# A change to a kernel

A Trainium2 kernel in raw Bass. Each change is traced through the code before it is run; then its result is given, and at the end why.

## The kernel

This version passes the check below. Parts that the changes do not touch are left out, as marked.

~~~python
from contextlib import ExitStack
import numpy as np
import concourse.bass as bass
from concourse import mybir
ALU = mybir.AluOpType
ACT = mybir.ActivationFunctionType
AX = mybir.AxisListType
RMAX = bass.bass_isa.ReduceOp.max
F32 = mybir.dt.float32
F16 = mybir.dt.float16
I32 = mybir.dt.int32
U32 = mybir.dt.uint32
U8 = mybir.dt.uint8
P = 128
N = 12500
D = 256
NE = 200000
NX = 8
# ... lines 19 to 24 left out
QT = 4
# ... lines 26 to 36 left out
SLOTS = QN * -(-CAP // QN)
SG = SLOTS // QN
ROW = D + 12
# ... lines 40 to 58 left out
def wait_count(engine, sem, value, register, step=1):
    if isinstance(value, int):
        engine.wait_ge(sem, value)
    else:
        engine.wait_ge(sem, register)
# ... lines 64 to 68 left out
def at(q, n=1):
    return bass.ds(q * n, n)
def kernel_program(nc, x, src, dst, src_tail, dst_tail, eps, W1, b1, W2, b2, gamma, beta, gate_w, gate_b,
# ... lines 72 to 74 left out
    with ExitStack() as whole:
# ... lines 76 to 80 left out
        with ExitStack() as gnn:
# ... lines 82 to 84 left out
            src_all = hold("src_all", [P, EP], I32)
            dst_all = hold("dst_all", [P, EP], F32)
            ctl = hold("ctl", [P, NG + 1], I32)
# ... lines 88 to 101 left out
def stage_norm(nc, x, src, dst, src_tail, dst_tail, eps, W1, b1, W2, b2, gamma, beta, table,
               ident, onesf, epsc, nodes, src_all, dst_all, ctl, base, iota, W1s, W2s, b1s, b2s, gam, bet):
    with ExitStack() as ctx:
        def sb(name, shape, dt):
            return ctx.enter_context(nc.sbuf_tensor(name, shape, dt))
        def sem(name):
            return ctx.enter_context(nc.semaphore(name))
# ... lines 109 to 118 left out
        dsti = sb("n_dsti", [P, EP], I32)
# ... lines 120 to 122 left out
        blki = sb("n_blki", [P, 2, NG], I32)
        blks = sb("n_blks", [P, 2, NG], I32)
        sfx = sb("n_sfx", [P, 2, NG + 128], F32)
        sfi = sb("n_sfi", [P, NG], I32)
        sfs = sb("n_sfs", [P, NG], I32)
        packed = sb("n_packed", [P, 2, NG], F32)
        s_x = [sem(f"n_x{j}") for j in range(R5)]
        s_tab = [sem(f"n_tab{j}") for j in range(R5)]
        s_pad, s_src, s_dst, s_w, s_eps = sem("n_pad"), sem("n_src"), sem("n_dst"), sem("n_w"), sem("n_eps_in")
        s_self, s_epsc, s_const, s_id = sem("n_self"), sem("n_epsc"), sem("n_const"), sem("n_id")
        s_stat, s_var, s_std, s_rst, s_xn = sem("n_stat"), sem("n_var"), sem("n_std"), sem("n_rst"), sem("n_xn")
        s_hi, s_term, s_lo = sem("n_hi"), sem("n_term"), sem("n_lo")
        s_ext, s_all, s_rng = sem("n_ext_s"), sem("n_all"), sem("n_rng")
        with nc.Block() as block:
            @block.sync
            def _(sp):
# ... lines 139 to 152 left out
                sp.dma_start(epsb[:, :], eps.unsqueeze(0).broadcast_to((P, 1))).then_inc(s_eps, 16)
# ... lines 154 to 175 left out
            def _(pool):
# ... lines 177 to 190 left out
                def term(q, j, rnd):
                    wait_count(pool, s_xn, q + 1, normed)
                    nc.gpsimd.tensor_tensor(nodes[:, at(q), :].rearrange("p a b -> p (a b)"),
                                            xin[:, j, :, :].rearrange("p t d -> p (t d)"),
                                            selfs[:, 0:1].broadcast_to((P, QT * D)), ALU.mult).then_inc(s_term, 1)
# ... lines 196 to 231 left out
            def _(dve):
                dve.wait_ge(s_eps, 16)
                nc.vector.tensor_scalar(selfs[:, :], epsb[:, :], 1.0, 1.0 / X_SCALE, ALU.add,
                                        ALU.mult).then_inc(s_self, 1)
# ... lines 236 to 248 left out
                def norm(q, j, rnd):
                    dve.wait_ge(s_std, q + 1)
                    nc.vector.reciprocal(rsl[:, j, :], sd[:, j, :]).then_inc(s_rst, 1)
                    dve.wait_ge(s_rst, q * 2 + 1)
                    nc.vector.scalar_tensor_tensor(out=off[:, j, :], in0=mv[:, j, :, 0], scalar=-1.0,
                                                   in1=rsl[:, j, :], op0=ALU.mult, op1=ALU.mult).then_inc(s_rst, 1)
# ... lines 255 to 258 left out
                def ranges(q, j, rnd):
                    if not isinstance(q, int):
                        return
                    if q == 3:
# ... lines 263 to 269 left out
                        nc.vector.tensor_scalar(ext[:, 0, :], low_of[:, :], -1.0, None, ALU.mult).then_inc(s_ext, 1)
                    if q == NQ - R5:
# ... lines 272 to 277 left out
                        nc.vector.tensor_scalar(blki[:, 0, :], allx[:, 0, :], -1.0, None, ALU.mult).then_inc(s_rng, 1)
# ... lines 279 to 289 left out
                        then(nc.vector.tensor_scalar(packed[:, 0, :], blks[:, 1, :], 128.0, 128.0, ALU.mult, ALU.add))
                        then(nc.vector.scalar_tensor_tensor(out=packed[:, 1, :], in0=sfs[:, :], scalar=16384.0,
                                                            in1=packed[:, 0, :], op0=ALU.mult, op1=ALU.add))
                        nc.vector.tensor_tensor(ctl[:, 0:NG], packed[:, 1, :], blks[:, 0, :], ALU.add)
                walk(dve, [(stat, 0), (norm, 1), (low, 2), (ranges, 0)], NQ, R5)
def stage_edges(nc, table, buf, ident, nodes, src_all, dst_all, ctl, base, iota, stats, W1s, W2s, b1s, b2s):
    with ExitStack() as ctx:
        def sb(name, shape, dt):
            return ctx.enter_context(nc.sbuf_tensor(name, shape, dt))
        def psum(name, shape, dt):
            return ctx.enter_context(nc.psum_tensor(name, shape, dt))
        def sem(name):
            return ctx.enter_context(nc.semaphore(name))
# ... lines 303 to 306 left out
        idx = sb("e_idx", [P, RG, GT], I32)
# ... lines 308 to 315 left out
        s_flush = sem("e_flush")
        s_free, s_zero, s_zeroed = sem("e_free"), sem("e_zero_s"), sem("e_zeroed")
        s_idx = [sem(f"e_idx{h}") for h in range(2)]
        s_got = [sem(f"e_got{r}") for r in range(RG)]
        s_hot, s_sum, s_add = sem("e_hot_s"), sem("e_sum"), sem("e_add")
        s_hrow, s_turn, s_hT, s_up, s_mid, s_down, s_h2 = (
            sem("e_hrow_s"), sem("e_turn"), sem("e_hT_s"), sem("e_up_s"), sem("e_mid_s"), sem("e_down_s"),
            sem("e_h2"))
        blocks_of = nodes[:, :, :].rearrange("p q (t d) -> p (q t) d", d=D)
        with nc.Block() as block:
# ... lines 326 to 347 left out
            def _(pool):
# ... lines 349 to 351 left out
                with pool.Fori(0, NG // RG):
                    for r in range(RG):
# ... lines 354 to 358 left out
                        for t in range(GT):
                            pool.indirect_dma_start(
                                got[:, r, t, :], None, table,
                                bass.IndirectOffsetOnAxis(ap=idx[:, r, t:t + 1], axis=0)).then_inc(s_got[r], 16)
# ... lines 363 to 449 left out
            def _(dve):
# ... lines 451 to 467 left out
                def add_sums(back, b):
                    place = dve.snap(place_of(back))
                    row = blocks_of[:, b, :].rearrange("p a d -> p (a d)")
                    return nc.vector.scalar_tensor_tensor(out=row, in0=sums[:, place, 0:D], scalar=1.0 / X_SCALE,
                                                          in1=row, op0=ALU.mult, op1=ALU.add)
# ... lines 473 to 483 left out
                with dve.Fori(0, NG // RG) as it:
                    for r in range(RG):
# ... lines 486 to 489 left out
                        with dve.Fori(first, end) as number:
                            place = dve.snap(place_of(0))
                            b, before = block_no(number), block_no(older)
                            nc.vector.scalar_tensor_tensor(
                                out=hot[:, place, :, :],
                                in0=dst_all[:, at(it * RG + r, GT)].unsqueeze(2).broadcast_to((P, GT, P)),
                                scalar=base[:, b], in1=iota[:, :].unsqueeze(1).broadcast_to((P, GT, P)),
# ... lines 497 to 503 left out
                        with dve.If(dve.snap(done) < whole):
# ... lines 505 to 517 left out
                            with dve.Fori(done, whole) as number:
                                q = quad(number)
                                dve.wait_ge(s_turn, q + 1)
                                nc.vector.tensor_scalar(hrow[:, :, :].rearrange("p t d -> p (t d)"),
                                                        nodes[:, at(q), :].rearrange("p a b -> p (a b)"),
                                                        1.0, None, ALU.mult).then_inc(s_hrow, 1)
# ... lines 524 to 531 left out
def stage_route(nc, x, gate_w, gate_b, buf, out, ident, onesf, epsc, nodes, stats, gam, bet):
    with ExitStack() as ctx:
        def sb(name, shape, dt):
            return ctx.enter_context(nc.sbuf_tensor(name, shape, dt))
        def psum(name, shape, dt):
            return ctx.enter_context(nc.psum_tensor(name, shape, dt))
        def sem(name):
            return ctx.enter_context(nc.semaphore(name))
# ... lines 540 to 551 left out
        row = sb("r_row", [P, R5, QT, ROW], F32)
# ... lines 553 to 570 left out
        slots = sb("r_slots", [P, R5, QT], I32)
# ... lines 572 to 575 left out
        s_gw, s_const, s_tri, s_rows, s_bn = sem("r_gw_s"), sem("r_const"), sem("r_tri_s"), sem("r_rows"), sem("r_bn")
        s_bnsd = sem("r_bnsd")
        s_x = [sem(f"r_x{j}") for j in range(R5)]
        s_out = [sem(f"r_out{j}") for j in range(R5)]
        s_scat = [sem(f"r_scat{j}") for j in range(R5)]
        s_hbn, s_turn, s_x2, s_var, s_std, s_rstd, s_xn, s_back, s_xT, s_logit = (
            sem("r_hbn_s"), sem("r_turn"), sem("r_x2_s"), sem("r_var"), sem("r_std"), sem("r_rstd"), sem("r_xn_s"),
            sem("r_back_s"), sem("r_xT_s"), sem("r_logit_s"))
        s_stat, s_hotv, s_hot, s_count, s_slotv, s_slot, s_node = (
            sem("r_stat"), sem("r_hotv"), sem("r_hot_s"), sem("r_count_s"), sem("r_slotv"), sem("r_slot_s"),
            sem("r_node_s"))
        with nc.Block() as block:
            @block.sync
            def _(sp):
                sp.dma_start(gw[:, :, :], gate_w.rearrange("(k p) e -> p k e", p=P)).then_inc(s_gw, 16)
                sp.dma_start(gb[:, :], gate_b.unsqueeze(0).broadcast_to((P, NX))).then_inc(s_gw, 16)
# ... lines 592 to 600 left out
                def store(q, j, rnd):
                    sp.wait_ge(s_x2, q + 1)
                    if isinstance(q, int) and q == NQ - 1:
                        sp.dma_start(out[q * QN:q * QN + P, :], row[:, j, 0, 0:D]).then_inc(s_out[j], 16)
                        sp.dma_start(out[q * QN + P:N, :], row[0:N - q * QN - P, j, 1, 0:D]).then_inc(s_out[j], 16)
                    else:
                        sp.dma_start(out[at(q, QN), :].rearrange("(t p) d -> p t d", p=P),
                                     row[:, j, :, 0:D]).then_inc(s_out[j], 16)
# ... lines 609 to 612 left out
            def _(pool):
                ready = counter(pool, "r_ready", R5 + 1)
                nc.gpsimd.memset(row[:, :, :, D + 3:D + 4], 0.0).then_inc(s_rows, 1)
# ... lines 616 to 622 left out
                bound = pool.to_reg(NX * SLOTS - 1)
                def scatter(q, j, rnd):
                    wait_count(pool, s_slot, q + 1, ready)
                    for t in range(QT):
                        pool.indirect_dma_start(
                            buf, bass.IndirectOffsetOnAxis(ap=slots[:, j, t:t + 1], axis=0), row[:, j, t, :], None,
                            bounds_check=bound, oob_is_err=False).then_inc(s_scat[j], 16)
                pool.wait_ge(s_rows, 1)
                walk(pool, [(scatter, 0)], NQ, R5)
                for j in range(R5):
                    pool.wait_ge(s_scat[j], 16 * QT * (NQ // R5))
# ... lines 634 to 673 left out
            def _(act):
# ... lines 675 to 685 left out
                def rows(q, j, rnd):
# ... lines 687 to 689 left out
                    for t in range(QT):
                        ins = nc.scalar.activation(xn[:, t, :], row[:, j, t, 0:D], ACT.Identity,
                                                   bias=row[:, j, t, D + 1:D + 2], scale=row[:, j, t, D:D + 1])
# ... lines 693 to 703 left out
            def _(dve):
# ... lines 705 to 708 left out
                nc.vector.reciprocal(bnr[:, :], bns[:, :]).then_inc(s_node, 1)
                dve.wait_ge(s_node, 1)
                nc.vector.tensor_tensor(scale[:, :], bnr[:, :], gam[:, :], ALU.mult).then_inc(s_node, 1)
                dve.wait_ge(s_node, 2)
                nc.vector.tensor_tensor(ms[:, :], bnv[:, :, 0], scale[:, :], ALU.mult).then_inc(s_node, 1)
# ... lines 714 to 719 left out
                def add(q, j, rnd):
# ... lines 721 to 725 left out
                    if not (isinstance(rnd, int) and rnd == 0):
                        dve.wait_ge(s_out[j], rnd * 16)
                        dve.wait_ge(s_scat[j], rnd * (16 * QT))
                    nc.vector.tensor_tensor(row[:, j, :, 0:D], turned[:, :, :], xin[:, j, :, :],
                                            ALU.add).then_inc(s_x2, 1)
                    dve.wait_ge(s_x2, q + 1)
                    for t in range(QT):
                        ins = nc.vector.bn_stats(st[:, j, t, :], row[:, j, t, 0:D])
# ... lines 734 to 738 left out
                def norm(q, j, rnd):
                    dve.wait_ge(s_std, q + 1)
                    nc.vector.reciprocal(row[:, j, :, D], sd[:, j, :]).then_inc(s_rstd, 1)
                    dve.wait_ge(s_rstd, q * 2 + 1)
                    nc.vector.scalar_tensor_tensor(out=row[:, j, :, D + 1], in0=mv[:, j, :, 0], scalar=-1.0,
                                                   in1=row[:, j, :, D], op0=ALU.mult, op1=ALU.mult
                                                   ).then_inc(s_rstd, 1)
                def pick(q, j, rnd):
                    CH = 10
                    def then(k, ins):
                        ins.then_inc(s_hotv, 1)
                        dve.wait_ge(s_hotv, q * CH + k)
                    dve.wait_ge(s_logit, q + 1)
                    if not (isinstance(q, int) and q == 0):
                        dve.wait_ge(s_count, q)
                    then(1, nc.vector.tensor_tensor(lg[:, :, :], logit[:, :, :],
                                                    gb[:, :].unsqueeze(1).broadcast_to((P, QT, NX)), ALU.add))
                    then(2, nc.vector.tensor_reduce(mx[:, :], lg[:, :, :], AX.X, ALU.max))
                    then(3, nc.vector.tensor_tensor(row[:, j, :, D + 4:ROW], lg[:, :, :],
                                                    mx[:, :].unsqueeze(2).broadcast_to((P, QT, NX)), ALU.subtract))
                    then(4, nc.vector.scalar_tensor_tensor(
                        out=cand[:, :, :], in0=row[:, j, :, D + 4:ROW], scalar=0.0,
                        in1=rev[:, :].unsqueeze(1).broadcast_to((P, QT, NX)), op0=ALU.is_ge, op1=ALU.mult))
                    then(5, nc.vector.tensor_reduce(best[:, :], cand[:, :, :], AX.X, ALU.max))
                    nc.vector.tensor_tensor(hot[:, :, :], rev[:, :].unsqueeze(1).broadcast_to((P, QT, NX)),
                                            best[:, :].unsqueeze(2).broadcast_to((P, QT, NX)),
                                            ALU.is_equal).then_inc(s_hotv, 1)
                    then(7, nc.vector.tensor_copy(seen[:, 0, :], seen[:, QT, :]))
                    for t in range(QT - 1):
                        then(8 + t, nc.vector.tensor_tensor(seen[:, t + 1, :], seen[:, t, :], hot[:, t, :], ALU.add))
                    nc.vector.tensor_tensor(seen[:, QT, :], seen[:, QT - 1, :], hot[:, QT - 1, :],
                                            ALU.add).then_inc(s_hot, 1)
                def place(q, j, rnd):
                    CH = 7
                    def then(k, ins):
                        ins.then_inc(s_slotv, 1)
                        dve.wait_ge(s_slotv, q * CH + k)
                    dve.wait_ge(s_count, q + 1)
                    dve.wait_ge(s_hot, q + 1)
                    then(1, nc.vector.tensor_tensor(mine[:, :, :], count[:, :, :], hot[:, :, :], ALU.mult))
                    then(2, nc.vector.tensor_reduce(pos[:, :], mine[:, :, :], AX.X, ALU.add))
                    then(3, nc.vector.scalar_tensor_tensor(out=slot[:, :], in0=best[:, :], scalar=-float(SLOTS),
                                                           in1=pos[:, :], op0=ALU.mult, op1=ALU.add))
                    nc.vector.tensor_scalar(over[:, :], pos[:, :], float(CAP), SKIP, ALU.is_gt,
                                            ALU.mult).then_inc(s_slotv, 1)
                    then(5, nc.vector.tensor_scalar(pad[:, :], node1[:, at(q, QT)], float(N), SKIP, ALU.is_gt,
                                                    ALU.mult))
                    nc.vector.tensor_scalar(row[:, j, :, D + 2], node1[:, at(q, QT)], 1.0, None,
                                            ALU.mult).then_inc(s_slotv, 1)
                    then(7, nc.vector.scalar_tensor_tensor(out=slot2[:, :], in0=slot[:, :],
                                                           scalar=float(NX * SLOTS - 1), in1=over[:, :],
                                                           op0=ALU.add, op1=ALU.add))
                    nc.vector.tensor_tensor(slots[:, j, :], slot2[:, :], pad[:, :], ALU.add).then_inc(s_slot, 1)
                walk(dve, [(place, 4), (add, 1), (pick, 3), (norm, 1)], NQ, R5)
def stage_experts(nc, buf, w1, xb1, w2, xb2, out, ident):
    with ExitStack() as ctx:
        def sb(name, shape, dt):
            return ctx.enter_context(nc.sbuf_tensor(name, shape, dt))
        def psum(name, shape, dt):
            return ctx.enter_context(nc.psum_tensor(name, shape, dt))
        def sem(name):
            return ctx.enter_context(nc.semaphore(name))
        NS = NX * SG
        R8 = 2 * SG
        RR = 4
        RW = R8
        MB = 4
        w1f = sb("x_w1f", [P, DK, F], F32)
        w2f = sb("x_w2f", [P, FC, D], F32)
        b1f = sb("x_b1f", [P, FC], F32)
        w1h = sb("x_w1h", [P, 2, DK, F], F16)
        w1l = sb("x_w1l", [P, 2, DK, F], F16)
        w2h = sb("x_w2h", [P, 2, FC, D], F16)
        w2l = sb("x_w2l", [P, 2, FC, D], F16)
        b1s = sb("x_b1s", [P, 2, FC], F32)
        b2s = sb("x_b2s", [P, 2, D], F32)
        row = sb("x_row", [P, RW, QT, ROW], F32)
        xn = sb("x_xn", [P, QT, D], F32)
        xTh = sb("x_xTh", [P, 2, DK, QN], F16)
        xTl = sb("x_xTl", [P, 2, DK, QN], F16)
        midf = sb("x_midf", [P, MB, QN], F32)
        midh = sb("x_midh", [P, 2, FC, QN], F16)
# ... lines 821 to 829 stand in the diff
        dn1 = sb("x_dn1", [P, QT, D], F32)
        fine = sb("x_fine", [P, QT, D], I32)
        res = sb("x_res", [P, RR, QT, D], F32)
        first_row = sb("x_first_row", [1, NX, SG * QT], F32)
        taken = sb("x_taken", [1, NX, SG * QT], F32)
        tiles = sb("x_tiles", [1, NX // 2, 2], F32)
        words = sb("x_words", [1, NX // 2], I32)
        turned = psum("x_turned", [P, DK, QN], F32)
        up = psum("x_up", [P, MB, QN], F32)
        down = psum("x_down", [P, QT, D], F32)
        s_row = [sem(f"x_row{j}") for j in range(RW)]
        s_scat = [sem(f"x_scat{j}") for j in range(RR)]
        s_zero, s_first, s_tiles, s_w, s_whi, s_split = (
            sem("x_zero"), sem("x_first"), sem("x_tiles_s"), sem("x_w"), sem("x_whi"), sem("x_split"))
        s_xn, s_turn, s_xT, s_xlo, s_up, s_mid, s_mlo, s_down, s_exp, s_meta, s_yv, s_res = (
            sem("x_xn_s"), sem("x_turn"), sem("x_xT_s"), sem("x_xlo"), sem("x_up_s"), sem("x_mid_s"), sem("x_mlo"),
            sem("x_down_s"), sem("x_exp"), sem("x_meta"), sem("x_yv"), sem("x_res_s"))
        def expert(j, rnd):
            return rnd * 2 + j // SG
        def landed(j, rnd):
            return rnd * (R8 // RR) + j // RR + 1
        def tile_counts(engine):
            word = engine.alloc_register("round_word")
            engine.wait_ge(s_tiles, 3)
            def take(s, j, rnd):
                if j == 0:
                    engine.reg_mov(word, engine.value_load(words[0:1, at(rnd)], min_val=0, max_val=1023))
            def branch(own, j, work, skip, narrow=False):
                if j == 0:
                    engine.reg_mov(own, word)
                used = engine.snap(engine.snap(own) % 32) if j < SG else engine.snap(engine.snap(own) // 32)
                with engine.If(used > j % SG * QT):
                    if narrow:
                        with engine.If(used > j % SG * QT + QT // 2):
                            work(QT)
                        with engine.Else():
                            work(QT // 2)
                    else:
                        work()
                with engine.Else():
                    skip()
            return take, branch
        with nc.Block() as block:
            @block.sync
            def _(sp):
                def weights(s, j, rnd):
                    e = expert(j, rnd)
                    if j % SG or (isinstance(s, int) and e + 1 >= NX):
                        return
                    if isinstance(s, int) and e == 0:
                        sp.wait_ge(s_split, 1)
                    else:
                        sp.wait_ge(s_res, e * SG)
                    fetch(e + 1, (j // SG + 1) % 2)
                def fetch(e, h):
                    sp.dma_start(w1f[:, :, :], w1[at(e), :, :].rearrange("a (k p) f -> p (a k) f", p=P)).then_inc(s_w, 16)
                    sp.dma_start(w2f[:, :, :], w2[at(e), :, :].rearrange("a (k p) d -> p (a k) d", p=P)).then_inc(s_w, 16)
                    with nc.allow_non_contiguous_dma(reason="small vector"):
                        sp.dma_start(b1f[:, :], xb1[at(e), :].rearrange("a (c p) -> p (a c)", p=P)).then_inc(s_w, 16)
                    sp.dma_start(b2s[:, h, :], xb2[at(e), :].broadcast_to((P, D))).then_inc(s_w, 16)
                def load(s, j, rnd):
                    if not (isinstance(s, int) and s < RW):
                        sp.wait_ge(s_res, s - RW + 1)
                    sp.dma_start(row[:, j, :, :],
                                 buf[at(s, QN), :].rearrange("(t p) d -> p t d", p=P)).then_inc(s_row[j], 16)
                with nc.allow_non_contiguous_dma(reason="one word of the first slot of each tile"):
                    sp.dma_start(first_row[:, :, :], buf.rearrange("(e g n) d -> n e g d", g=SG * QT, n=P)[0:1, :, :, D + 2]
                                 ).then_inc(s_first, 16)
                fetch(0, 0)
                walk(sp, [(load, 0), (weights, 3)], NS, R8)
            @block.gpsimd
            def _(pool):
                take, branch = tile_counts(pool)
                lows = pool.alloc_register("lows_word")
                ready = counter(pool, "x_ready", R8 + 1 - 3)
                bound = pool.to_reg(N - 1)
                def low_hidden(s, j, rnd):
                    def work():
                        if not (isinstance(s, int) and s < 2):
                            pool.wait_ge(s_down, s - 1)
                        for c in range(FC):
                            pool.wait_ge(s_mid, s * FC + c + 1)
                            nc.gpsimd.tensor_tensor(midl[:, j % 2, c, :], midf[:, c % MB, :], midh[:, j % 2, c, :],
                                                    ALU.subtract).then_inc(s_mlo, 1)
                    def skip():
                        if not (isinstance(s, int) and s == 0):
                            pool.wait_ge(s_mlo, s * FC)
                        pool.sem_inc(s_mlo, FC)
                    branch(lows, j, work, skip)
                def scatter(s, j, rnd):
                    r = j % RR
# ... lines 921 to 927 stand in the diff
                for j in range(RR):
                    pool.wait_ge(s_scat[j], 16 * QT * (NS // RR))
            @block.tensor
            def _(pe):
                take, branch = tile_counts(pe)
                ups = pe.alloc_register("ups_word")
                downs = pe.alloc_register("downs_word")
                def turn(s, j, rnd):
                    pe.wait_ge(s_xn, s + 1)
                    if not (isinstance(s, int) and s == 0):
                        pe.wait_ge(s_xlo, s)
                    for k in range(DK):
                        for t in range(QT):
                            ins = nc.tensor.transpose(turned[:, k, t * P:(t + 1) * P],
                                                      xn[:, t, k * P:(k + 1) * P], ident[:, :])
                    ins.then_inc(s_turn, 1)
                def product_up(s, j, rnd):
                    h = j // SG
                    def work(tiles):
                        pe.wait_ge(s_split, expert(j, rnd) + 1)
                        pe.wait_ge(s_xlo, s + 1)
                        for c in range(FC):
                            cols = slice(c * P, (c + 1) * P)
                            if not (isinstance(s, int) and s == 0 and c < MB):
                                pe.wait_ge(s_mid, s * FC + c + 1 - MB)
                            passes = [(w, x, k) for k in range(DK) for w, x in ((w1h, xTh), (w1h, xTl), (w1l, xTh))]
                            for n, (w, x, k) in enumerate(passes):
                                ins = nc.tensor.matmul(up[:, c % MB, 0:tiles * P], w[:, h, k, cols],
                                                       x[:, j % 2, k, 0:tiles * P],
                                                       start=(n == 0), stop=(n == len(passes) - 1))
                            ins.then_inc(s_up, 1)
                    def skip():
                        if not (isinstance(s, int) and s == 0):
                            pe.wait_ge(s_up, s * FC)
                        pe.sem_inc(s_up, FC)
                    branch(ups, j, work, skip, narrow=True)
                def product_down(s, j, rnd):
                    h = j // SG
                    def work(tiles):
                        pe.wait_ge(s_mlo, s * FC + FC)
                        if not (isinstance(s, int) and s == 0):
                            pe.wait_ge(s_yv, s * 7 - 6)
                        for t in range(tiles):
                            rows = slice(t * P, (t + 1) * P)
                            passes = [(m, w, k) for k in range(FC)
                                      for m, w in ((midh, w2h), (midh, w2l), (midl, w2h))]
                            for n, (m, w, k) in enumerate(passes):
                                ins = nc.tensor.matmul(down[:, t, :], m[:, j % 2, k, rows], w[:, h, k, :],
                                                       start=(n == 0), stop=(n == len(passes) - 1))
                        ins.then_inc(s_down, 1)
                    def skip():
                        if not (isinstance(s, int) and s == 0):
                            pe.wait_ge(s_down, s)
                        pe.sem_inc(s_down, 1)
                    branch(downs, j, work, skip, narrow=True)
                walk(pe, [(take, 0), (turn, 0), (product_up, 1), (product_down, 2)], NS, R8)
            @block.scalar
            def _(act):
                take, branch = tile_counts(act)
                mids = act.alloc_register("mids_word")
                def columns(s, j, rnd):
                    act.wait_ge(s_turn, s + 1)
                    if not (isinstance(s, int) and s < 2):
                        act.wait_ge(s_up, s * FC - FC)
                    nc.scalar.activation(xTh[:, j % 2, :, :], turned[:, :, :], ACT.Identity,
                                         scale=X_SCALE).then_inc(s_xT, 1)
                def expo(s, j, rnd):
                    act.wait_ge(s_row[j], rnd * 16 + 16)
                    if not (isinstance(s, int) and s == 0):
                        act.wait_ge(s_meta, s * 3)
                    nc.scalar.activation(ex[:, :, :], row[:, j, :, D + 4:ROW], ACT.Exp).then_inc(s_exp, 1)
                def hidden(s, j, rnd):
                    h = j // SG
                    def work():
                        if not (isinstance(s, int) and s < 2):
                            act.wait_ge(s_down, s - 1)
                        act.wait_ge(s_split, expert(j, rnd) + 1)
                        for c in range(FC):
                            act.wait_ge(s_up, s * FC + c + 1)
                            if not (isinstance(s, int) and s == 0 and c < MB):
                                act.wait_ge(s_mlo, s * FC + c + 1 - MB)
                            for m in (midf[:, c % MB, :], midh[:, j % 2, c, :]):
                                ins = nc.scalar.activation(m, up[:, c % MB, :], ACT.Relu, bias=b1s[:, h, c:c + 1],
                                                           scale=MID_SCALE / (X_SCALE * W_SCALE))
                            ins.then_inc(s_mid, 1)
                    def skip():
                        if not (isinstance(s, int) and s == 0):
                            act.wait_ge(s_mid, s * FC)
                        act.sem_inc(s_mid, FC)
                    branch(mids, j, work, skip)
                def split(s, j, rnd):
                    e = expert(j, rnd) + 1
                    if j % SG or (isinstance(s, int) and e >= NX):
                        return
                    if not (isinstance(s, int) and e == 1):
                        act.wait_ge(s_down, (e - 1) * SG)
                    high_weights(e, (j // SG + 1) % 2)
                def high_weights(e, h):
                    act.wait_ge(s_w, e * 64 + 64)
                    nc.scalar.activation(w1h[:, h, :, :], w1f[:, :, :], ACT.Identity, scale=W_SCALE)
                    nc.scalar.activation(w2h[:, h, :, :], w2f[:, :, :], ACT.Identity, scale=W_SCALE
                                         ).then_inc(s_whi, 1)
                high_weights(0, 0)
                walk(act, [(take, 0), (expo, 0), (columns, 0), (hidden, 1), (split, 3)], NS, R8)
            @block.vector
            def _(dve):
                dve.wait_ge(s_first, 16)
                nc.vector.tensor_scalar(taken[:, :, :], first_row[:, :, :], 0.5, None, ALU.is_gt).then_inc(s_tiles, 1)
                dve.wait_ge(s_tiles, 1)
                nc.vector.tensor_reduce(tiles[:, :, :].rearrange("p a b -> p (a b)"), taken[:, :, :], AX.X,
                                        ALU.add).then_inc(s_tiles, 1)
                dve.wait_ge(s_tiles, 2)
                nc.vector.scalar_tensor_tensor(out=words[:, :], in0=tiles[:, :, 1], scalar=32.0, in1=tiles[:, :, 0],
                                               op0=ALU.mult, op1=ALU.add).then_inc(s_tiles, 1)
                take, branch = tile_counts(dve)
                ends = dve.alloc_register("ends_word")
                def norm(s, j, rnd):
                    dve.wait_ge(s_row[j], rnd * 16 + 16)
                    if not (isinstance(s, int) and s == 0):
                        dve.wait_ge(s_turn, s)
                    for t in range(QT):
                        ins = nc.vector.tensor_scalar(xn[:, t, :], row[:, j, t, 0:D], row[:, j, t, D:D + 1],
                                                      row[:, j, t, D + 1:D + 2], ALU.mult, ALU.add)
                    ins.then_inc(s_xn, 1)
                def split(s, j, rnd):
                    e = expert(j, rnd) + 1
                    if j % SG or (isinstance(s, int) and e >= NX):
                        return
                    low_weights(e, (j // SG + 1) % 2)
                def low_weights(e, h):
                    dve.wait_ge(s_whi, e + 1)
                    nc.vector.tensor_scalar(b1s[:, h, :], b1f[:, :], MID_SCALE, None, ALU.mult)
                    nc.vector.scalar_tensor_tensor(out=w1l[:, h, :, :], in0=w1f[:, :, :], scalar=W_SCALE,
                                                   in1=w1h[:, h, :, :], op0=ALU.mult, op1=ALU.subtract)
                    nc.vector.scalar_tensor_tensor(out=w2l[:, h, :, :], in0=w2f[:, :, :], scalar=W_SCALE,
                                                   in1=w2h[:, h, :, :], op0=ALU.mult, op1=ALU.subtract
                                                   ).then_inc(s_split, 1)
                def low_columns(s, j, rnd):
                    dve.wait_ge(s_xT, s + 1)
                    nc.vector.scalar_tensor_tensor(out=xTl[:, j % 2, :, :], in0=turned[:, :, :], scalar=X_SCALE,
                                                   in1=xTh[:, j % 2, :, :], op0=ALU.mult, op1=ALU.subtract
# ... lines 1069 to 1082 stand in the diff
                    r = j % RR
                    def then(k, ins):
                        ins.then_inc(s_yv, 1)
                        dve.wait_ge(s_yv, s * 7 + k)
                    def work():
                        dve.wait_ge(s_down, s + 1)
                        dve.wait_ge(s_w, expert(j, rnd) * 64 + 64)
                        then(1, nc.vector.scalar_tensor_tensor(
# ... lines 1091 to 1103 stand in the diff
                        if not isinstance(s, int):
                            dve.reg_add(guard_seen, guard_seen, 7)
                        if not (isinstance(s, int) and s == 0):
                            dve.wait_ge(s_yv, s * 7)
                            dve.wait_ge(s_res, s)
                        dve.sem_inc(s_yv, 7)
                        dve.sem_inc(s_res, 1)
                    branch(ends, j, work, skip)
                low_weights(0, 0)
                dve.wait_ge(s_zero, 1)
                walk(dve, [(take, 0), (norm, 0), (meta, 0), (split, 4), (finish, 3), (low_columns, 0)], NS, R8)
def kernel(x, src, dst, L0_gnn_eps, L0_gnn_W1, L0_gnn_b1, L0_gnn_W2, L0_gnn_b2, L0_gnn_gamma, L0_gnn_beta,
           L0_ffn_gate_w, L0_ffn_gate_b, L0_ffn_w1, L0_ffn_b1, L0_ffn_w2, L0_ffn_b2):
    import concourse.bacc as bacc
    from concourse.bass_utils import run_bass_kernel_spmd
    def edge_tiles(a):
        a = np.asarray(a)
        return np.ascontiguousarray(a[:EFULL * P].reshape(EFULL, P).T), np.ascontiguousarray(a[EFULL * P:, None])
    src_full, src_tail = edge_tiles(src)
    dst_full, dst_tail = edge_tiles(dst)
    arrays = {
        "x": x, "src": src_full, "dst": dst_full, "src_tail": src_tail, "dst_tail": dst_tail, "eps": L0_gnn_eps,
        "W1": L0_gnn_W1, "b1": L0_gnn_b1, "W2": L0_gnn_W2, "b2": L0_gnn_b2, "gamma": L0_gnn_gamma,
        "beta": L0_gnn_beta, "gate_w": L0_ffn_gate_w, "gate_b": L0_ffn_gate_b, "w1": L0_ffn_w1, "xb1": L0_ffn_b1,
        "w2": L0_ffn_w2, "xb2": L0_ffn_b2,
    }
    nc = bacc.Bacc("TRN2", target_bir_lowering=False, num_devices=1)
    ins, aps = {}, {}
    for name, a in arrays.items():
        a = np.ascontiguousarray(a)
        ins[f"in_{name}"] = a
        aps[name] = nc.dram_tensor(f"in_{name}", a.shape, mybir.dt.from_np(a.dtype), kind="ExternalInput").ap()
    out = nc.dram_tensor("out", (N, D), F32, kind="ExternalOutput").ap()
    kernel_program(nc, out=out, **aps)
    return run_bass_kernel_spmd(nc, [ins], core_ids=[0]).results[0]["out"]
~~~

## The check

Each version is built for the chip and then run in the instruction-level simulator with its race detector on. The run must end, and the outputs must be finite and agree with the reference within bounds. A version can fail by a data race, a semaphore race, a deadlock, NaN or inf, wrong values, a read of memory that it has not written, or a refusal by the build. The simulator fills memory that was never written with NaN and refuses most reads of bytes that still belong to an earlier tile. The race detector takes semaphore waits and drains, with what follows from them, as order. Queue order serves between TensorE's matmuls and transposes, except in the row-tile case below; on another engine it does not order a compute instruction's write after an earlier compute instruction's read, whatever the distance. It also counts as data races, when nothing orders them, two engines on one PSUM bank and 32-partition quadrant, reads included; two matmuls from different row tiles of one tiling mode into one bank and quadrant; and two Pool instructions in which different Q7 cores both read or both write the same 16 partitions, the cores being counted from each operand's start partition. A wait on an engine's compute instruction covers its earlier compute instructions. Most reads of SBUF or PSUM bytes last written under another tensor's name are refused, padding included.

## Change 1, to the kernel above

~~~diff
--- before.py
+++ after.py
@@ -821,9 +821,9 @@
         midl = sb("x_midl", [P, 2, FC, QN], F16)
         ex = sb("x_ex", [P, QT, NX], F32)
         tot = sb("x_tot", [P, QT], F32)
-        prob = sb("x_prob", [P, RR, QT], F32)
+        prob = sb("x_prob", [P, RW, QT], F32)
         gone = sb("x_gone", [P, QT], F32)
-        nodei = sb("x_nodei", [P, RR, QT], I32)
+        nodei = sb("x_nodei", [P, RW, QT], I32)
         yb = sb("x_yb", [P, QT, D], F32)
         y = sb("x_y", [P, QT, D], F32)
         up1 = sb("x_up1", [P, QT, D], F32)
@@ -921,7 +921,7 @@
                     wait_count(pool, s_res, s + 1, ready)
                     for t in range(QT):
                         pool.indirect_dma_start(
-                            out, bass.IndirectOffsetOnAxis(ap=nodei[:, r, t:t + 1], axis=0),
+                            out, bass.IndirectOffsetOnAxis(ap=nodei[:, j, t:t + 1], axis=0),
                             res[:, r, t, :], None, bounds_check=bound, oob_is_err=False).then_inc(s_scat[r], 16)
                 nc.gpsimd.memset(res[:, :, :, :], 0.0).then_inc(s_zero, 1)
                 walk(pool, [(take, 0), (low_hidden, 1), (scatter, 3)], NS, R8)
@@ -1069,14 +1069,14 @@
                                                    ).then_inc(s_xlo, 1)
                 def meta(s, j, rnd):
                     dve.wait_ge(s_exp, s + 1)
-                    if not (isinstance(s, int) and s < RR):
-                        dve.wait_ge(s_scat[j % RR], (landed(j, rnd) - 1) * (16 * QT))
+                    if not (isinstance(s, int) and s < RW):
+                        dve.wait_ge(s_scat[j % RR], (landed(j, rnd) - 2) * (16 * QT))
                     nc.vector.tensor_reduce(tot[:, :], ex[:, :, :], AX.X, ALU.add).then_inc(s_meta, 1)
                     nc.vector.tensor_scalar(gone[:, :], row[:, j, :, D + 2], 0.5, SKIP, ALU.is_lt,
                                             ALU.mult).then_inc(s_meta, 1)
                     dve.wait_ge(s_meta, s * 3 + 2)
-                    nc.vector.reciprocal(prob[:, j % RR, :], tot[:, :])
-                    nc.vector.scalar_tensor_tensor(out=nodei[:, j % RR, :], in0=row[:, j, :, D + 2], scalar=-1.0,
+                    nc.vector.reciprocal(prob[:, j, :], tot[:, :])
+                    nc.vector.scalar_tensor_tensor(out=nodei[:, j, :], in0=row[:, j, :, D + 2], scalar=-1.0,
                                                    in1=gone[:, :], op0=ALU.add, op1=ALU.add).then_inc(s_meta, 1)
                 guard_seen = counter(dve, "x_guard_seen", (R8 - 3) * 7 + 6)
                 def finish(s, j, rnd):
@@ -1091,13 +1091,15 @@
                             out=yb[:, :, :], in0=down[:, :, :], scalar=1.0 / (MID_SCALE * W_SCALE),
                             in1=b2s[:, j // SG, :].unsqueeze(1).broadcast_to((P, QT, D)), op0=ALU.mult, op1=ALU.add))
                         then(2, nc.vector.tensor_tensor(y[:, :, :], yb[:, :, :],
-                                                        prob[:, r, :].unsqueeze(2).broadcast_to((P, QT, D)), ALU.mult))
+                                                        prob[:, j, :].unsqueeze(2).broadcast_to((P, QT, D)), ALU.mult))
                         nc.vector.tensor_scalar(up1[:, :, :], y[:, :, :], 0.0, 1e4, ALU.is_gt, ALU.mult).then_inc(s_yv, 1)
                         nc.vector.tensor_scalar(dn1[:, :, :], y[:, :, :], 0.0, -1e4, ALU.is_lt, ALU.mult).then_inc(s_yv, 1)
                         then(5, nc.vector.tensor_scalar(fine[:, :, :], y[:, :, :], 0.0, 0.0, ALU.mult, ALU.is_equal))
                         nc.vector.tensor_tensor(up1[:, :, :], up1[:, :, :], dn1[:, :, :], ALU.add).then_inc(s_yv, 1)
                         wait_count(dve, s_yv, s * 7 + 6, guard_seen, 7)
                         then(7, nc.vector.copy_predicated(up1[:, :, :], fine[:, :, :], y[:, :, :]))
+                        if not (isinstance(s, int) and s < RR):
+                            dve.wait_ge(s_scat[r], (landed(j, rnd) - 1) * (16 * QT))
                         nc.vector.tensor_tensor(res[:, r, :, :], up1[:, :, :], row[:, j, :, 0:D],
                                                 ALU.add).then_inc(s_res, 1)
                     def skip():
~~~

### Trace

1. The diff, in order.
 - `prob` and `nodei` go from `[P, RR, QT]` to `[P, RW, QT]` (SBUF).
 - `scatter` reads its offsets from `nodei[:, j, t:t + 1]` instead of slot r. Its data still come from `res[:, r, t, :]`, and it still increments `s_scat[r]`.
 - `meta` replaces its wait on `s_scat[j % RR]`: the guard goes from s < RR to s < RW, and the count from landed - 1 to landed - 2. Its writes go to `prob[:, j, :]` and `nodei[:, j, :]`.
 - `finish` reads `prob[:, j, :]`. Inside `work()` it gains a wait on `s_scat[r]` for landed - 1, just before the `res` write.

2. Shapes and space. `RR = 4`, `RW = R8 = 2 * SG`. The line that defines CAP is left out. `landed` adds `rnd * (R8 // RR)` per round and r is `j % RR`, so R8 has to be a multiple of 4 and SG even. The numbers below use SG = 4, R8 = 8, NS = 32; the shape of the argument does not hang on it. Each buffer grows from 4 x 4 x 4 = 64 bytes to 128 bytes per partition, so 128 bytes are added in all. j runs 0..7, inside RW. The offset is still an I32 SBUF column, and the operand kinds are unchanged.

3. Who writes `prob[:, j, :]` before `finish` reads it? `meta(s)` writes it with `reciprocal(prob[:, j, :], tot[:, :])`; the next instruction increments `s_meta` and covers the reciprocal. The walk has `(meta, 0)` and `(finish, 3)`, so `meta(s+1)` runs between them on the same engine and waits for `s_meta` at (s+1)*3 + 2, past all three of tile s. At the tail, `meta(s+1)` is missing only for the last tile. There ACT and DVE steps follow, and the `s_yv` wait of the previous `finish` (`then(7, ...)`) covers DVE's earlier instructions. Rewriting `prob[:, j]` at tile s follows `finish(s-8)`, whose `then(2, ...)` waited for its reader. `prob` is covered.

4. `res` reuse. With SG = 4, `landed(j, rnd)` equals s // 4 + 1. In `finish(4)` the count is landed(4,0) - 1 = 1, giving 64: scatter 0 has landed before `res[:, 0]` is rewritten. At s = 17, landed = 5, count 256, the four scatters 1, 5, 9 and 13. At s = 31, landed = 8, count 448, seven scatters. Scatter s itself cannot have been issued, since it waits for `s_res` at s + 1. So on the `work()` path the wait names every scatter issued so far on `s_scat[r]`, and 64 per scatter (4 DMAs of 16) can be reached in one way only. This wait is sound.

5. `nodei` reuse. `meta(s)` rewrites slot j, last read by scatter s - 8. At s = 8: landed(0,1) - 2 = 3 - 2 = 1, count 64, scatter 0. At s = 19: landed = 5, count 192, scatters 3, 7 and 11; 11 is s - 8. At s = 31: landed 8, count 384, the last named being 23. The arithmetic picks the intended scatter.

6. Can anything else meet that count? `s_scat[r]` is shared by all scatters of residue r, so scatter s - 4 adds to it too. On DVE, step s - 1 runs `finish(s-4)` and step s then runs `meta(s)`. So `s_res` may already have released scatter s - 4 when `meta(s)` waits. Before the change the count was landed - 1, which included s - 4, the newest one possible. Now one younger scatter may be in flight beneath the wait.

7. Does the new wait in `finish(s-4)` close this? On the `work()` path it waits for landed(s-4) - 1 = landed(s) - 2, the same count, before it increments `s_res`. Scatter s - 4 is then issued only after scatters up to s - 8 have fully landed, and the wait in `meta(s)` is already met by the right increments. With every tile worked, the step closes.

8. The `skip()` path. Its printed lines wait for `s_yv` and `s_res` only, then `dve.sem_inc(s_yv, 7)` and `dve.sem_inc(s_res, 1)`. No wait on `s_scat` stands there. `scatter` has no `branch`: `wait_count(pool, s_res, s + 1, ready)` is followed by four DMAs with `.then_inc(s_scat[r], 16)` whether or not the tile was skipped. For a skipped tile 11, `meta(11)` waited for landed 3 - 2 = 1, i.e. 64, scatter 3 only. Nothing waited for scatter 7. `finish(11)` skips, releases scatter 11, and scatters 7 and 11 can be in flight together on `s_scat[3]`. `meta(15)` waits for (4 - 2) * 64 = 128: 64 from scatter 3, plus 64 from any mix of 7 and 11.

9. Does queue order help? The Trainium skill's page on DMA says that two DMAs in flight sharing one semaphore let the later one's early engine completions fill the count for the earlier one, and asks for one semaphore per in-flight slot. Both scatters being on the Pool queue does not order their completions. `meta(15)` would then write `nodei[:, 7]`, which scatter 7 may still be reading, so a data race follows from the same hole. Before the change `meta(11)` waited for scatter 7 ahead of the skip, and the hole did not exist.

10. Are tiles skipped in the run? Work needs `used > j % SG * QT`. With SG = 4 the last quad of an expert needs more than 12 used tiles, that is, more than 1536 tokens. 12500 tokens over 8 experts average 1562, so an uneven routing leaves some expert under that, and a larger SG makes skips more certain. A skip at any tile from 4 to 27 with a later tile of the same residue is enough. CAP and the inputs are not printed, so this is likely rather than proved.

11. Other places: the guard s < RW leaves out only first uses of slots. No cycle arises, as the landed - 1 wait in `finish(s)` needs scatter s - 4, which needs only `finish(s-4)`. `up1` and `row` keep their waits.

12. Weighing. Slots, counts and space hold, and the worked path is fully ordered. The moved wait is missing on the skipped path, which leaves the wait in `meta` reachable by increments of two scatters. The forecast is a semaphore race first, with the data race on `nodei` behind it. A pass remains possible if no tile in that range is skipped.

Verdict before the run: it fails with a semaphore race (chance of passing: 22 in 100).

### Result

The version failed with a semaphore race.

~~~text
SemaphoreRace: Pool (I-5592) increments semaphore 199:x_scat3 from 64 to 80 and is not ordered after DVE (I-16123)'s wait for it >= 64, which can be met by Pool (I-5357) (incremented it to 16), Pool (I-5358) (incremented it to 32), Pool (I-5359) (incremented it to 48), Pool (I-5360) (incremented it to 64) and also by Pool (I-5358) (incremented it to 32), Pool (I-5359) (incremented it to 48), Pool (I-5360) (incremented it to 64) and this update: on hardware the wait may pass after either.
~~~

## Trying a fix

Step 8 found this hole. With its SG = 4, I-16123's wait on `x_scat3` for 64 fits `meta(11)`: I-5357 to I-5360 are scatter 3, I-5592 the first DMA of scatter 7, released by `skip()` at tile 7. That path needs the wait that `work()` has.

~~~diff
--- before.py
+++ after.py
@@ -1110,4 +1110,6 @@
                             dve.wait_ge(s_res, s)
                         dve.sem_inc(s_yv, 7)
+                        if not (isinstance(s, int) and s < RR):
+                            dve.wait_ge(s_scat[r], (landed(j, rnd) - 1) * (16 * QT))
                         dve.sem_inc(s_res, 1)
                     branch(ends, j, work, skip)
~~~

Both paths of `finish(s)` now wait for scatter s - 4 before `s_res` releases scatter s, so only one scatter per `s_scat[r]` is in flight and the wait in `meta` has one way to be met. No count or space changes. Scatter s - 4 needs only `finish(s - 4)`, so no cycle closes. The remaining risk is one more computed count in the loop's skip branch, or a fault hidden so far; a pass is likely. Chance of passing: 88 in 100.

The patched version passed the check.

The run confirms that with the wait in `skip()` the check reports no race; the patched version was not run on a chip. That tile 7 was skipped stays an inference. The patch cures the fault; a skipped tile, which writes no `res`, now holds DVE for scatter s - 4. The forecast's "needs only `finish(s - 4)`" is false: Pool walks `low_hidden(s - 2)`, with its `s_mid` wait, ahead of that scatter; no cycle follows. The definition of `walk` is left out, so this order is read from its lists alone.

## Why change 1 failed

The rule comes from the message and from the Trainium skill's DMA page: DMAs in flight that share a semaphore can fill each other's count, so a wait can pass early on a chip. Whether `nodei` is still being read then is not said. Before the change, `meta` waited for landed - 1 scatters ahead of the branch, so a skipped tile waited too before its scatter was released.

The trace in hindsight. Step 8 decided it: "No wait on `s_scat` stands there", with an unconditional scatter. Its example, tile 11 with `meta(15)`, is the same hole as the reported one, four tiles later. Step 11 is false in "needs only `finish(s-4)`", for the reason given above for the forecast. Steps 2 and 10 rested on the unprinted CAP, and step 10 also on the inputs; the patch, which changes `skip()` alone and removes the report, bears out that a tile is skipped. The `nodei` race of step 9 was not reported; in the patched version scatter s - 4 is released only after scatter s - 8 has landed on either path, which removes it.

To carry over. When a semaphore wait moves into one arm of a branch, check that each increment which the other arm releases on the same semaphore is ordered after any wait that does not count it, or after the increments which that wait counts.
